# A change to a kernel

A Trainium2 kernel in raw Bass. Each change is traced through the code before it is run; then its result is given, and at the end why.

## The inputs

From the reference program:

~~~python
kernel_name = 'mk_gps_d1_gnn_r8_88f187'
~~~

The reference program's inputs, by name, type and shape:

~~~text
x: float32 [12500, 256]
src: int32 [212500]
dst: int32 [212500]
L0_gnn_weight: float32 [512, 256]
L0_gnn_bias: float32 [256]
L0_mix_Wqkv: float32 [1536, 256]
L0_mix_Wout: float32 [256, 512]
L0_mix_bout: float32 [256]
L0_ffn_W_gat: float32 [256, 16]
L0_ffn_att_src: float32 [4, 4]
L0_ffn_att_dst: float32 [4, 4]
L0_ffn_b_gat: float32 [16]
L0_ffn_ln_gamma: float32 [16]
L0_ffn_ln_beta: float32 [16]
L0_ffn_W1: float32 [4, 256, 512]
L0_ffn_b1: float32 [4, 512]
L0_ffn_W2: float32 [4, 512, 256]
L0_ffn_b2: float32 [4, 256]
L0_ffn_edge_index: int32 [2, 131072]
~~~

## The kernel

This version passes the check below. Parts that the changes do not touch are left out, as marked.

~~~python
import concourse.bass as bass
from concourse import mybir
from contextlib import ExitStack
f32 = mybir.dt.float32
i32 = mybir.dt.int32
bf16 = mybir.dt.bfloat16
ALU = mybir.AluOpType
ACT = mybir.ActivationFunctionType
AX = mybir.AxisListType
N, D = 12500, 256
NP = 125
NT = N // NP
NG = NT // 4
P = 128
EG = 212500
EF = 131072
GC = 1664
GJ = GC // P
FC = EF // P
HEADS, DH = 8, 64
INNER = HEADS * DH
NE = 4
RH = 4
ROW = 28
REC = 24
FAR = 16000.0
NEG = -1.0e30
MAGIC = 12582912.0
EPS = 1e-5
GU = 16
HU = GU // 2
SPANS = GC // GU
QUAD = 4
ID_BITS = 14
ID_MASK = (1 << ID_BITS) - 1
KEY_ONE = 1 << 30
AD_ROWS = EF + N + (P - NP) * NT
RES_ROWS = EF + 1 + P
LEVELS = 17
LANE_LEVELS = 10
W = 64
NB = FC // W
NBUF = 3
YR = 8
AR = 4
FT = 20
FG = NT // FT
NS = 2 * SPANS
MIX_AT = NT + 3
HISTS = FC // 8
POST_AT = 2 * SPANS + 4 - NT
SPANS_AT = SPANS - NT // 2
PLACES_AT = HISTS + 4
LN_TILES = -(-N // P)
LB = 14
LN_FIRST, LN_STEP = 28, 12
LN_BATCHES = LN_TILES // LB
LN_LEFT = N - (LN_TILES - 1) * P
def walk(eng, last, stages):
    on = lambda s: tuple(begin <= s - lag < end for lag, begin, end, _ in stages)
    def half(s, i):
        for works, (lag, _, _, emit) in zip(on(s), stages):
            if works:
                k = s - lag
                emit(k + i * 4, k // 2 + i * 2, k % 2, k // 2 % 2)
# ... lines 66 to 79 left out
def wait_after(eng, sem, value):
    if not (isinstance(value, int) and value <= 0):
        eng.wait_ge(sem, value)
def repeat(eng, count, body):
    with eng.If(count > 0):
        with eng.Fori(0, count) as i:
            body(i)
def to_all(row):
    return row.broadcast_to([P, row.shape[1]])
def along(a, n):
    return a.rearrange("p (m o) -> p m o", o=1).broadcast_to([a.shape[0], a.shape[1], n])
def row_of(a, n):
    return a.rearrange("(o f) -> o f", o=1).broadcast_to([NP, n])
def swaps_before(level):
    if level <= LANE_LEVELS:
        return 0
    home = LANE_LEVELS * (LANE_LEVELS + 1) // 2
    return home + sum(2 + (m - LANE_LEVELS) + LANE_LEVELS for m in range(LANE_LEVELS + 1, level))
def unit_after(b):
    t = int((b + 1) * 5.65) + 3
    return t if t % 4 < 2 else t + 4 - t % 4
def build(nc, x, src, dst, gnn_w, gnn_b, wqkv, wkv_t, wout_t, bout, w_gat, att_src, att_dst,
          b_gat, ln_g, ln_b, w1, b1, w2, b2, fedge, out):
    ctx = ExitStack()
    with ctx:
        sb = lambda name, shape, dt=f32: ctx.enter_context(nc.sbuf_tensor(name, shape, dt))
        pb = lambda name, shape, dt=f32: ctx.enter_context(nc.psum_tensor(name, shape, dt))
        sem = lambda name: ctx.enter_context(nc.semaphore(name))
        dram = lambda name, shape, dt=f32: nc.dram_tensor(name, shape, dt, kind="Internal").ap()
# ... lines 109 to 122 left out
        iota_j = sb("iota_j", [P, P])
# ... lines 124 to 130 left out
        wkv = arena[:, 4096:6144].rearrange("p (k f) -> p k f", k=2)
# ... lines 132 to 151 left out
        PS = [pb(f"PS{k}", [P, 512]) for k in range(8)]
        graph = ExitStack()
        gb = lambda name, shape, dt=f32: graph.enter_context(nc.sbuf_tensor(name, shape, dt))
# ... lines 155 to 167 left out
        flat = setup.enter_context(nc.sbuf_tensor("flat", [P, 18176], f32))[:]
        at = [0]
        def take(cols, dt=f32):
            v = flat[:, at[0]:at[0] + cols]
            at[0] += cols
            assert at[0] <= 18176
            return v if dt == f32 else v.bitcast(dt)
# ... lines 175 to 194 left out
        with nc.Block() as block:
            @block.sync
            def _(sp):
                FULL = EG // (P * P) * P * P
# ... lines 199 to 203 left out
                for t_i, a in ((gd_i, dst), (gs_i, src)):
                    sp.dma_start(t_i[:, 0:GJ - 1, :], a[0:FULL].rearrange("(j p e) -> p j e", p=P, e=P)).then_inc(s_gd, 16)
                    sp.dma_start(t_i[0:rows, GJ - 1, :], a[FULL:FULL + rows * P].rearrange("(p e) -> p e", e=P)).then_inc(s_gd, 16)
                    sp.dma_start(t_i[rows:rows + 1, GJ - 1, 0:left - rows * P],
                                 a[FULL + rows * P:EG].rearrange("(p e) -> p e", p=1)).then_inc(s_gd, 16)
                sp.dma_start(wkv, wkv_t.rearrange("(k p) f -> p k f", p=P)).then_inc(s_w, 16)
                sp.dma_start(wq, wqkv[0:INNER, :].rearrange("(k p) f -> p k f", p=P)).then_inc(s_w, 16)
                sp.dma_start(wo, wout_t.rearrange("(k p) f -> p k f", p=P)).then_inc(s_w, 16)
                sp.dma_start(wg[:], gnn_w.rearrange("(k p) f -> p k f", p=P)).then_inc(s_w, 16)
# ... lines 213 to 224 left out
            def _(pool):
                nc.gpsimd.memset(wide[:], 0.0)
                nc.gpsimd.memset(above[:], 1.0)
                nc.gpsimd.memset(ones[:], 1.0)
                nc.gpsimd.iota(iota_j[:], [[1, P]], base=0, channel_multiplier=0, allow_small_or_imprecise_dtypes=True)
                nc.gpsimd.iota(iota_p[:], [[0, 1]], base=0, channel_multiplier=1, allow_small_or_imprecise_dtypes=True)
                nc.gpsimd.iota(neg_first[:], [[-NP, NT]], base=0, channel_multiplier=0, allow_small_or_imprecise_dtypes=True)
# ... lines 232 to 239 left out
            def _(dve):
# ... lines 241 to 245 left out
                def copy_out(first, last):
                    for k in range(first, last):
                        _, to, n = turned[k]
                        dve.wait_ge(s_tr, k + 1)
                        v.tensor_copy(to, PS[k % 2][:, 0:n * P]).then_inc(s_trc, 1)
                dve.wait_ge(s_gd, 96)
                v.tensor_copy(g_f, gd_i)
# ... lines 253 to 282 left out
                def no_less(n, f):
                    f(hold[:, holds[0]:holds[0] + n])
                    holds[0] += n
# ... lines 286 to 302 left out
                dve.wait_ge(s_w, 9 * 16)
                heads = wkv.rearrange("p k (h e) -> p (k h) e", e=DH)
                v.tensor_reduce(small[:, 0:32], heads, AX.X, ALU.add)
                v.drain()
                v.tensor_scalar(small[:, 0:32], small[:, 0:32], 1.0 / DH, None, ALU.mult)
                v.drain()
                v.tensor_tensor(heads, heads, along(small[:, 0:32], DH), ALU.subtract)
                v.tensor_tensor(bias_x[:], bias_x[:], bout_b[:], ALU.add)
                v.drain()
# ... lines 312 to 319 left out
            def _(pe):
                pe.wait_ge(s_const, 2)
                pe.wait_ge(s_gf, 1)
                for k, (of, _, n) in enumerate(turned):
                    if k >= 2:
                        pe.wait_ge(s_trc, k - 1)
                    for q in range(n):
                        last = nc.tensor.transpose(PS[k % 2][:, q * P:(q + 1) * P], of[:, q, :], ident)
                    last.then_inc(s_tr, 1)
        setup.close()
        with ExitStack() as stage, nc.Block() as block:
            one = lambda name, shape, dt=f32: stage.enter_context(nc.sbuf_tensor(name, shape, dt))
            ev = lambda name: stage.enter_context(nc.semaphore(name))
# ... lines 333 to 342 left out
            AGAIN = PS[2]
# ... lines 344 to 351 left out
            def ln_rows(a, b):
                m = LB - (b == LN_BATCHES - 1)
                parts = [(a[b * LB * P:(b * LB + m) * P, :].rearrange("(j p) d -> p j d", p=P), x_all[:, b * LB:b * LB + m, :])]
                if m < LB:
                    parts.append((a[N - LN_LEFT:N, :], x_all[0:LN_LEFT, LN_TILES - 1, :]))
                return parts
            TR = PS[0:2]
# ... lines 359 to 368 left out
            def chunks_again(eng):
                return eng.value_load(gplan[0:1, SPANS:SPANS + 1], min_val=0, max_val=GC)
            def if_any(eng, count, body):
                with eng.If(count > 0):
                    body(count)
# ... lines 374 to 384 left out
                def add_again(count):
                    pool.wait_ge(s_xs, (LN_BATCHES + 1) * 16)
                    with pool.Fori(0, count) as c:
                        pool.wait_ge(s_ai, c * 16 + 16)
                        pool.sem_inc(s_gate, 1)
                        pool.indirect_dma_start(out=again_row[:, 0:D], out_offset=None, in_=xn_rows,
                                                in_offset=bass.IndirectOffsetOnAxis(ap=again_i[:, 0:1], axis=0)).then_inc(s_ar, 16)
# ... lines 392 to 408 left out
                def add_again(count):
                    with sp.Fori(0, count) as c:
                        sp.wait_ge(s_af, c + 1)
                        sp.dma_start(again_i[:], gsrc[:, bass.ds(c, 1)]).then_inc(s_ai, 16)
                    sp.wait_ge(s_af, GC + 1)
                    sp.dma_start(sum_rows[N + P:2 * N + P, :].rearrange("(t p) c -> p t c", p=NP), all_sums).then_inc(s_as, 16)
                    sp.wait_ge(s_as, 16)
                if_any(sp, chunks_again(sp), add_again)
            @block.vector
            def _(dve):
# ... lines 419 to 432 left out
                def exchange(k, bit):
                    pairs = lambda a: a.rearrange("p (a two s) -> p a two s", two=2, s=1 << bit)
                    of, to = pairs(keys[k % 2]), pairs(keys[(k + 1) % 2])
                    v.tensor_tensor(to[:, :, 0, :], of[:, :, 0, :], of[:, :, 1, :], ALU.min)
                    last = v.tensor_tensor(to[:, :, 1, :], of[:, :, 0, :], of[:, :, 1, :], ALU.max)
                    calls[0] += 1
                    return last
                def first_norm():
                    b = calls[1]
                    if b < LN_BATCHES and calls[0] >= LN_FIRST + LN_STEP * b:
                        dve.wait_ge(s_sd, b + 1)
                        v.reciprocal(rs[:, of_batch(b)], sd[:, of_batch(b)]).then_inc(s_rs, 1)
                        calls[1] += 1
                def turn(k, trip):
                    dve.wait_ge(s_ps, 2 * trip + 1)
                    v.tensor_copy(keys[(k + 1) % 2][:, 0:512], TR[0][:, :])
                    dve.wait_ge(s_ps, 2 * trip + 2)
                    v.tensor_copy(keys[(k + 1) % 2][:, 512:1024], TR[1][:, :])
                    v.drain()
# ... lines 452 to 499 left out
                v.tensor_scalar(lane[:, 0:1], node[:, FC - 1:FC], 1.0, None, ALU.add).then_inc(s_nl, 1)
                v.tensor_tensor(keep[:, 1:FC], node[:, 1:FC], node[:, 0:FC - 1], ALU.is_equal)
                v.memset(keep[:, 0:1], 0.0)
                v.tensor_scalar(free, node, node[:, 0:1], None, ALU.is_equal)
                v.drain()
                v.tensor_scalar(gap[:], keep[:], 1.0, -NEG, ALU.subtract, ALU.mult)
# ... lines 506 to 508 left out
                v.drain()
                v.tensor_tensor(lane[:, 3:4], lane[:, 2:3], node[:, 0:1], ALU.is_equal)
                v.tensor_scalar(lane[:, 4:5], lane[:, 1:2], float(FC), None, ALU.is_equal)
                v.scalar_tensor_tensor(out=lane[:, 5:6], in0=iota_p[:], scalar=float(FC), in1=lane[:, 1:2], op0=ALU.mult, op1=ALU.add)
                v.drain()
                v.tensor_tensor(lane[:, 4:5], lane[:, 4:5], lane[:, 3:4], ALU.mult)
                def add_again(count):
# ... lines 516 to 520 left out
                    with dve.Fori(0, count) as c:
                        with dve.Fori(0, NT) as t:
                            v.tensor_scalar(again_rel[:], gdst[:, bass.ds(c, 1)], neg_first[:, bass.ds(t, 1)], None, ALU.add)
                            v.drain()
                            v.tensor_scalar(again_oh[:], iota_j[:, 0:NP], again_rel[:], None, ALU.is_equal).then_inc(s_ao, 1)
                            dve.wait_ge(s_ap, c * NT + t + 1)
                            this = all_sums[:, bass.ds(t, 1), :].rearrange("p o c -> p (o c)")
# ... lines 528 to 532 left out
            def _(act):
                a = nc.scalar.activation
                for b in range(LN_BATCHES):
                    act.wait_ge(s_xa[b], 16 if b < LN_BATCHES - 1 else 32)
                    for j in range(b * LB, (b + 1) * LB):
                        a(off[:, j - b * LB, :], x_all[:, j, :], ACT.Copy, scale=-1.0 / D, accum_out=nm[:, j:j + 1])
                    act.drain()
                    for j in range(b * LB, (b + 1) * LB):
                        a(off[:, j - b * LB, :], x_all[:, j, :], ACT.Square, bias=nm[:, j:j + 1], accum_out=vs[:, j:j + 1])
                    act.drain()
                    a(sd[:, of_batch(b)], vs[:, of_batch(b)], ACT.Sqrt, bias=eps_c[:], scale=1.0 / D).then_inc(s_sd, 1)
# ... lines 544 to 558 left out
                def add_again(count):
                    with pe.Fori(0, count) as c:
                        with pe.Fori(0, NT) as t:
                            pe.wait_ge(s_ar, c * 16 + 16)
                            pe.wait_ge(s_ao, c * NT + t + 1)
                            nc.tensor.matmul(AGAIN[0:NP, 0:D + 1], again_oh[:], again_row[:], start=True, stop=True).then_inc(s_ap, 1)
                if_any(pe, chunks_again(pe), add_again)
        with ExitStack() as stage, nc.Block() as block:
            one = lambda name, shape, dt=f32: stage.enter_context(nc.sbuf_tensor(name, shape, dt))
            two = lambda name, shape, dt=f32: [one(f"{name}{u}", shape, dt) for u in range(2)]
            ev = lambda name: stage.enter_context(nc.semaphore(name))
            ring = lambda name, shape, dt=f32: [[one(f"{name}{w}{h}", shape, dt) for h in range(2)] for w in range(2)]
            rows, oh = ring("rows", [P, HU, D + 1]), ring("oh", [P, HU, P])
            rel = [one(f"rel{h}", [P, HU]) for h in range(2)]
            at_first, kept = two("at_first", [P, 1]), two("kept", [P, D + 1])
            m_in, rdeg = two("m_in", [NP, D + 1]), one("rdeg", [NP, 1])
            x_n, x_t = two("x_n", [NP, D]), two("x_t", [P, 2 * NP])
            k_sb, v_sb, sq = two("k_sb", [NP, INNER]), two("v_sb", [NP, INNER]), one("sq", [NP, 2, INNER])
            ss, rr = two("ss", [NP, 16]), two("rr", [NP, 8])
            dt_sb = one("dt_sb", [P, 4, P])
            u_sb = one("u_sb", [P, 4, D])
            cnt_s, upto, none = one("cnt_s", [NT, NP]), one("upto", [NT, NP]), one("none", [NT, NP])
            from_s, last_s, some, spare = (one(n, [NT, NP]) for n in ("from_s", "last_s", "some", "spare"))
            s_t, p_t, x_in = two("s_t", [P, 2 * NP]), two("p_t", [P, 2 * NP]), two("x_in", [NP, D])
            ssq, rstd = two("ssq", [NP, 1]), two("rstd", [NP, 1])
            gsq = one("gsq", [NP, D])
            x1, x2, x2_t = two("x1", [P, D]), two("x2", [NP, D]), two("x2_t", [P, 2 * NP])
            st6, mv, rt = two("st6", [NP, 6]), two("mv", [NP, 2]), two("rt", [NP, ROW])
            nothing = one("nothing", [P, REC])
            SUM, XT, CNT, DT, KP, VP = PS[0], PS[1], PS[2], PS[3], PS[4:6], PS[6:8]
            UP, MP = PS[4:6], PS[6]
            ST, GM, X2, H = PS[1], PS[4:6], PS[6], PS[7]
            s_ini = ev("s_ini")
            s_sp = ev("s_sp")
            s_ohr, s_used = [ev(f"s_ohr{h}") for h in range(2)], [ev(f"s_used{h}") for h in range(2)]
            s_rows = [[ev(f"s_rows{w}{q}") for q in range(GU // QUAD)] for w in range(2)]
            s_kept = ev("s_kept")
            s_ms = ev("s_ms")
            s_mean = ev("s_mean")
            s_ml = [ev(f"s_ml{u}") for u in range(2)]
            s_xl = [ev(f"s_xl{u}") for u in range(2)]
            s_turn = ev("s_turn")
            s_turnc = ev("s_turnc")
            s_ts = [ev(f"s_ts{u}") for u in range(2)]
            s_kv = ev("s_kv")
            s_sq = ev("s_sq")
            s_ss = ev("s_ss")
            s_kc = ev("s_kc")
            s_rt = ev("s_rt")
            s_vn = ev("s_vn")
            s_dt = ev("s_dt")
# ... lines 610 to 633 left out
            def _(sp):
# ... lines 635 to 638 left out
                def load(j, _, u, w):
                    sp.wait_ge(s_turn, j + 1)
                    sp.dma_start(x_n[u][:], xn_rows[bass.ds(j * NP, NP), :]).then_inc(s_xl[u], 16)
                def store_turned(j, _, u, w):
                    sp.wait_ge(s_turnc, j + 2)
                    sp.dma_start(xn_turned[bass.ds(j, 1), :, :].rearrange("o p c -> p (o c)"), x_t[u][:]).then_inc(s_ts[u], 16)
                def load_second(_, t, u, w):
                    sp.wait_ge(s_mixd, 4)
                    for e in range(NE):
                        sp.dma_start(w2_sb[:, e, :, :], w2[e].rearrange("(k p) f -> p k f", p=P)).then_inc(s_w2, 16)
                def load_first(_, t, u, w):
                    sp.wait_ge(s_ohm, 2 + 2 * HISTS)
                    for e in range(NE):
                        sp.dma_start(w1_sb[:, :, e, :], w1[e].rearrange("(k p) f -> p k f", p=P)).then_inc(s_w1, 16)
                def store_sums(s, g, h, w):
                    if h == 0:
                        sp.wait_ge(s_kept, g + 2)
                        wait_after(sp, s_ms, g * 16)
                        node = sp.value_load(gplan[0:1, bass.ds(g, 1)], min_val=0, max_val=N - 1)
                        sp.dma_start(sum_rows[bass.ds(node, P), :], kept[w][:]).then_inc(s_ms, 16)
                def load_sums(j, t, u, w):
                    sp.wait_ge(s_ms, (t + (SPANS_AT + u)) * 16)
                    wait_after(sp, s_st, j - 1)
                    sp.dma_start(m_in[u][:], sum_rows[bass.ds(base + j * NP, NP), :]).then_inc(s_ml[u], 16)
                def load_post(j, _, u, w):
                    sp.wait_ge(s_x2, j + 1)
                    if isinstance(j, int) and j < 2:
                        sp.wait_ge(s_ts[u], 16 * NT // 2)
                    sp.dma_start(x_in[u][:], x[bass.ds(j * NP, NP), :]).then_inc(s_pl[u], 16)
                    sp.dma_start(p_t[u][:], xn_turned[bass.ds(j, 1), :, :].rearrange("o p c -> p (o c)")).then_inc(s_pl[u], 16)
                def store_x1(j, _, u, w):
                    sp.wait_ge(s_x2, j + 3)
                    sp.dma_start(x1_rows[bass.ds(j, 1), :, :].rearrange("o p c -> p (o c)"), x1[u][:]).then_inc(s_x1s[u], 16)
                def store_x2(j, _, u, w):
                    sp.wait_ge(s_x2c, j + 2)
                    sp.dma_start(x2_turned[bass.ds(j, 1), :, :].rearrange("o p c -> p (o c)"), x2_t[u][:]).then_inc(s_x2s[u], 16)
                def store_rt(j, _, u, w):
                    sp.wait_ge(s_hc, j + 2)
                    sp.dma_start(route_rows[bass.ds(j * NP, NP), :], rt[u][:]).then_inc(s_rts[u], 16)
# ... lines 678 to 689 left out
            def _(pool):
                nc.gpsimd.iota(spare[:], [[1, NP]], base=EF, channel_multiplier=NP, allow_small_or_imprecise_dtypes=True).then_inc(s_sp, 1)
                for s in range(NS):
                    g, h, w = s // 2, s % 2, s // 2 % 2
                    pool.wait_ge(s_used[h], g + 1)
                    for q in range(HU):
                        pool.indirect_dma_start(out=rows[w][h][:, q, 0:D], out_offset=None, in_=xn_rows,
                                                in_offset=bass.IndirectOffsetOnAxis(ap=gsrc[:, s * HU + q:s * HU + q + 1], axis=0)
                                                ).then_inc(s_rows[w][(h * HU + q) // QUAD], 16)
                for t in range(NT):
                    pool.wait_ge(s_hc, t + 2)
                    pool.indirect_dma_start(out=ad_rows, out_offset=bass.IndirectOffsetOnAxis(ap=start_i[:, t:t + 1], axis=0),
                                            in_=ad_all[:, t, :], in_offset=None).then_inc(s_ads, 16)
            @block.vector
            def _(dve):
                v = nc.vector
                for h in range(2):
                    for w in range(2):
                        v.memset(rows[w][h][:, :, D:D + 1], 1.0)
                    v.memset(x1[h][:], 0.0)
                    v.memset(rt[h][:], 1.0)
                v.memset(nothing[:, 0:20], 0.0)
                v.memset(nothing[:, 20:REC], NEG)
                v.memset(ad_all[:], 0.0)
                v.memset(dt_sb[:], 0.0)
                v.memset(none[:], 0.0)
                v.drain()
                for w in range(2):
                    v.memset(kept[w][:], 0.0)
                v.drain()
                dve.sem_inc(s_ini, 1)
                dve.sem_inc(s_vn, 2)
                dve.sem_inc(s_x1, 1)
                dve.sem_inc(s_x2, 2)
                dve.sem_inc(s_hc, 1)
                def one_hot(s, g, h, w):
                    v.drain()
                    v.tensor_scalar(rel[h][:], gdst[:, bass.ds(s * HU, HU)], neg_node[:, bass.ds(g, 1)], None, ALU.add)
                    v.drain()
                    dve.wait_ge(s_used[h], g + 1)
                    if h == 0:
                        v.tensor_tensor(at_first[w][:], step[:, bass.ds(g, 1)], iota_p[:], ALU.is_equal)
                    for q in range(HU):
                        last = v.tensor_scalar(oh[w][h][:, q, :], iota_j[:], rel[h][:, q:q + 1], None, ALU.is_equal)
                    last.then_inc(s_ohr[h], 1)
                def mean(j, _, u, w):
                    dve.wait_ge(s_ml[u], (j - u) * 8 + 16)
                    v.tensor_scalar(rdeg[:], m_in[u][:, D:D + 1], 1.0, None, ALU.max)
                    v.drain()
                    v.reciprocal(rdeg[:], rdeg[:])
                    v.drain()
                    v.tensor_scalar(m_in[u][:, 0:D], m_in[u][:, 0:D], rdeg[:], None, ALU.mult).then_inc(s_mean, 1)
                def spread(j, _, u, w):
                    dve.wait_ge(s_sq, j + 1)
                    v.tensor_reduce(ss[u][:], sq[:].rearrange("p s (h e) -> p (s h) e", e=DH), AX.X, ALU.add).then_inc(s_ss, 1)
                def values(j, _, u, w):
                    dve.wait_ge(s_rt, j + 1)
                    v.reciprocal(ss[u][:], ss[u][:])
                    v.drain()
                    v.tensor_tensor(rr[u][:], ss[u][:, 0:8], ss[u][:, 8:16], ALU.mult)
                    v.drain()
                    dve.wait_ge(s_dt, j + 1)
                    v.tensor_tensor(v_sb[u][:].rearrange("p (h e) -> p h e", e=DH),
                                    VP[u][0:NP, :].rearrange("p (h e) -> p h e", e=DH), along(rr[u][:], DH),
                                    ALU.mult).then_inc(s_vn, 1)
                def hist(i, _, u, w):
                    for h in range(2):
                        dve.wait_ge(s_ohm, i * 2 + (h + 1))
                        for to, of, n in ((oh_hi, hi_e, NT), (oh_lo, lo_e, NP)):
                            last = v.tensor_tensor(to[:, 4 * h:4 * h + 4, :],
                                                   iota_j[:, 0:n].rearrange("p (o n) -> p o n", o=1).broadcast_to([P, 4, n]),
                                                   along(of[:, bass.ds(i * 8 + 4 * h, 4)], n), ALU.is_equal)
                        last.then_inc(s_oh, 1)
                def mixed(_, t, u, w):
                    dve.wait_ge(s_mixp, 1)
                    for lo in (0, DH):
                        last = v.tensor_scalar(dt_sb[lo:lo + DH, :, lo:lo + DH],
                                               DT[lo:lo + DH, :].rearrange("p (q d) -> p q d", q=4)[:, :, lo:lo + DH],
                                               1.0 / N, None, ALU.mult)
                    last.then_inc(s_mixd, 1)
                    for q in range(2):
                        dve.wait_ge(s_mixp, q + 2)
                        v.tensor_copy(u_sb[:, 2 * q:2 * q + 2, :], UP[q][:, :].rearrange("p (q f) -> p q f", q=2)).then_inc(s_mixd, 1)
                    dve.wait_ge(s_mixp, 4)
                    v.tensor_copy(mix[:], MP[:, :].rearrange("p (k f) -> p k f", k=2)).then_inc(s_mixd, 1)
                def places(_, t, u, w):
                    dve.wait_ge(s_plp, 1)
                    v.tensor_copy(cnt_s[:], CNT[0:NT, 0:NP])
                    v.drain()
                    v.tensor_tensor_scan(out=upto[:], data0=cnt_s[:], data1=none[:], initial=0.0, op0=ALU.add, op1=ALU.add).then_inc(s_pld, 1)
# ... lines 780 to 783 left out
                    dve.wait_ge(s_plp, 2)
                    v.tensor_copy(small[0:NT, 32:33], CNT[0:NT, 511:512])
                    v.drain()
                    v.tensor_scalar(from_s[:], from_s[:], small[0:NT, 32:33], None, ALU.add)
# ... lines 788 to 796 left out
                    dve.wait_ge(s_plp, 3)
                    v.tensor_copy(start_i[0:NP, :], CNT[0:NP, P:P + NT])
                    v.tensor_copy(end_i[0:NP, :], CNT[0:NP, P + NT:P + 2 * NT])
                def residual(j, _, u, w):
                    dve.wait_ge(s_nrm, j + 1)
                    dve.wait_ge(s_pl[u], (j - u) * 16 + 32)
                    wait_after(dve, s_x1s[u], (j - u) * 8)
                    G, MX = GM[u][0:NP, 0:D], GM[u][0:NP, D:2 * D]
# ... lines 805 to 816 left out
                def second_norm(j, _, u, w):
                    dve.wait_ge(s_std, j + 1)
                    v.reciprocal(rstd[u][:], rstd[u][:])
                    v.drain()
                    v.tensor_scalar(x2[u][:], x1[u][0:NP, :], mv[u][:, 0:1], rstd[u][:], ALU.subtract, ALU.mult).then_inc(s_x2, 1)
                def router_row(j, _, u, w):
                    dve.wait_ge(s_h, j + 1)
                    wait_after(dve, s_rts[u], (j - u) * 8)
                    v.tensor_copy(rt[u][:, 0:20].rearrange("p (h e) -> p h e", e=5)[:, :, 0:4],
                                  H[0:NP, 0:16].rearrange("p (h e) -> p h e", e=4))
                    v.tensor_copy(ad_all[0:NP, bass.ds(j, 1), :].rearrange("p o h -> p (o h)"), H[0:NP, 20:24])
                    v.tensor_copy(rt[u][:, 20:ROW], H[0:NP, 16:24]).then_inc(s_hc, 1)
# ... lines 829 to 834 left out
            def _(act):
                a = nc.scalar.activation
                act.sem_inc(s_turnc, 1)
                act.sem_inc(s_kept, 1)
                act.sem_inc(s_stc, 1)
                act.sem_inc(s_x2c, 1)
                def turn_copy(j, _, u, w):
                    act.wait_ge(s_turn, j + 3)
                    wait_after(act, s_ts[u], (j - u) * 8)
                    a(x_t[u][:], XT[:, 0:2 * NP], ACT.Copy).then_inc(s_turnc, 1)
                def keep_sums(s, g, h, w):
                    if h:
                        act.wait_ge(s_used[1], g + 3)
                        wait_after(act, s_ms, (g - 1) * 16)
                        a(kept[w][:], SUM[:, 0:D + 1], ACT.Copy).then_inc(s_kept, 1)
                def squares(j, _, u, w):
                    act.wait_ge(s_kv, j + 1)
                    wait_after(act, s_ss, j)
                    a(sq[:, 0, :], KP[u][0:NP, :], ACT.Square)
                    a(sq[:, 1, :], VP[u][0:NP, :], ACT.Square).then_inc(s_sq, 1)
                    act.wait_ge(s_dt, j + 1)
                    a(k_sb[u][:], KP[u][0:NP, :], ACT.Copy).then_inc(s_kc, 1)
                def roots(j, _, u, w):
                    act.wait_ge(s_ss, j + 1)
                    a(ss[u][:], ss[u][:], ACT.Sqrt, bias=eps_c[0:NP, :], scale=1.0 / DH).then_inc(s_rt, 1)
                def turn_mean(j, _, u, w):
                    act.wait_ge(s_st, j + 1)
                    a(s_t[u][:], ST[:, 0:2 * NP], ACT.Copy).then_inc(s_stc, 1)
                def norms(j, _, u, w):
                    act.wait_ge(s_lin, j + 1)
                    a(gsq[:], GM[u][0:NP, 0:D], ACT.Square, accum_out=ssq[u][:])
                    act.drain()
                    a(ssq[u][:], ssq[u][:], ACT.Sqrt).then_inc(s_nrm, 1)
                def std(j, _, u, w):
                    act.wait_ge(s_x1, j + 2)
                    a(rstd[u][:], mv[u][:, 1:2], ACT.Sqrt, bias=eps_c[0:NP, :]).then_inc(s_std, 1)
                def turn_x2(j, _, u, w):
                    act.wait_ge(s_x2p, j + 1)
                    wait_after(act, s_x2s[u], (j - u) * 8)
                    a(x2_t[u][:], X2[:, 0:2 * NP], ACT.Copy).then_inc(s_x2c, 1)
                walk(act, POST_AT + NT + 7, [
                    (1, 0, NS, keep_sums), (3, 0, NT, roots), (2, 0, NT, squares), (1, 0, NT, turn_copy),
                    (POST_AT + 2, 0, NT, norms), (POST_AT + 3, 0, NT, std), (POST_AT + 1, 0, NT, turn_mean), (POST_AT + 4, 0, NT, turn_x2)])
            @block.tensor
            def _(pe):
                mm = nc.tensor.matmul
                zero = lambda to, m, n, **kw: mm(to, zeros_b[:, 0:m], zeros_b[:, 0:n], **kw)
                zero(CNT[0:NT, 0:NP], NT, NP, start=True, stop=False)
                zero(DT[:, :], P, 512, start=True, stop=False)
                pe.sem_inc(s_turn, 2)
                pe.sem_inc(s_ohm, 2)
# ... lines 886 to 888 left out
                def sums(s, g, h, w):
                    if h == 0:
                        pe.wait_ge(s_kept, g + 1)
                    pe.wait_ge(s_ohr[h], g + 1)
                    for q in range(HU):
                        if q % QUAD == 0:
                            pe.wait_ge(s_rows[w][(h * HU + q) // QUAD], (g - w) * 8 * QUAD + 16 * QUAD)
                        last = mm(SUM[:, 0:D + 1], oh[w][h][:, q, :], rows[w][h][:, q, :], start=h == 0 and q == 0, stop=h == 1 and q == HU - 1)
                    if h == 0:
                        last = mm(SUM[0:1, 0:D + 1], at_first[w][:], kept[1 - w][:], start=False, stop=False)
                    last.then_inc(s_used[h], 1)
                def turn(j, _, u, w):
                    pe.wait_ge(s_xl[u], (j - u) * 8 + 16)
                    pe.wait_ge(s_turnc, j + 1)
                    for k in range(2):
                        last = nc.tensor.transpose(XT[:, k * NP:(k + 1) * NP], x_n[u][:, k * P:(k + 1) * P], ident[0:NP, 0:NP])
                    last.then_inc(s_turn, 1)
                def keys_values(j, _, u, w):
                    pe.wait_ge(s_turnc, j + 2)
                    pe.wait_ge(s_vn, j + 1)
                    wait_after(pe, s_kc, j - 1)
                    for k in range(2):
                        mm(KP[u][0:NP, :], x_t[u][:, k * NP:(k + 1) * NP], wkv[:, k, 0:INNER], start=k == 0, stop=k == 1)
                    for k in range(2):
                        last = mm(VP[u][0:NP, :], x_t[u][:, k * NP:(k + 1) * NP], wkv[:, k, INNER:2 * INNER],
                                  start=k == 0, stop=k == 1)
                    last.then_inc(s_kv, 1)
                def outer(j, _, u, w):
                    pe.wait_ge(s_kc, j + 1)
                    pe.wait_ge(s_vn, j + 3)
                    for q in range(4):
                        last = mm(DT[:, q * P:(q + 1) * P], v_sb[u][:, q * P:(q + 1) * P], k_sb[u][:, q * P:(q + 1) * P],
                                  start=False, stop=False)
                    last.then_inc(s_dt, 1)
                def count_nodes(i, _, u, w):
                    for h in range(2):
                        pe.wait_ge(s_oh, i * 2 + (h + 1))
                        for q in range(4 * h, 4 * h + 4):
                            last = mm(CNT[0:NT, 0:NP], oh_hi[:, q, :], oh_lo[:, q, :], start=False, stop=False)
                        last.then_inc(s_ohm, 1)
                def mixed(_, t, u, w):
                    zero(DT[:, :], P, 512, start=False, stop=True).then_inc(s_mixp, 1)
                    pe.wait_ge(s_mixd, 1)
                    for q in range(4):
                        last = mm(UP[q // 2][:, (q % 2) * D:(q % 2 + 1) * D], dt_sb[:, q, :], wo[:, q, :], start=True, stop=True)
                        if q % 2:
                            last.then_inc(s_mixp, 1)
                    pe.wait_ge(s_mixd, 3)
                    for k in range(2):
                        for q in range(4):
                            last = mm(MP[:, k * D:(k + 1) * D], wq[:, q, k * P:(k + 1) * P], u_sb[:, q, :], start=q == 0, stop=q == 3)
                    last.then_inc(s_mixp, 1)
                    pe.wait_ge(s_mixd, 4)
                def places(_, t, u, w):
                    zero(CNT[0:NT, 0:NP], NT, NP, start=False, stop=True).then_inc(s_plp, 1)
                    pe.wait_ge(s_pld, 1)
                    mm(CNT[0:NT, 511:512], above[0:NT, 0:NT], upto[:, NP - 1:NP], start=True, stop=True).then_inc(s_plp, 1)
                    pe.wait_ge(s_pld, 2)
                    nc.tensor.transpose(CNT[0:NP, P:P + NT], from_s[:], ident[0:NT, 0:NT])
                    nc.tensor.transpose(CNT[0:NP, P + NT:P + 2 * NT], last_s[:], ident[0:NT, 0:NT]).then_inc(s_plp, 1)
                def turn_mean(j, _, u, w):
                    pe.wait_ge(s_mean, j + 1)
                    pe.wait_ge(s_stc, j + 1)
                    for k in range(2):
                        last = nc.tensor.transpose(ST[:, k * NP:(k + 1) * NP], m_in[u][:, k * P:(k + 1) * P], ident[0:NP, 0:NP])
                    last.then_inc(s_st, 1)
                def linear(j, _, u, w):
                    G, MX = GM[u][0:NP, 0:D], GM[u][0:NP, D:2 * D]
                    pe.wait_ge(s_stc, j + 2)
                    pe.wait_ge(s_pl[u], (j - u) * 16 + 32)
                    wait_after(pe, s_x1, j)
                    for k in range(2):
                        xk = p_t[u][:, k * NP:(k + 1) * NP]
                        mm(G, xk, wg[:, k, :], start=k == 0, stop=False)
                        mm(G, s_t[u][:, k * NP:(k + 1) * NP], wg[:, 2 + k, :], start=False, stop=k == 1)
                    for k in range(2):
                        last = mm(MX, p_t[u][:, k * NP:(k + 1) * NP], mix[:, k, :], start=k == 0, stop=k == 1)
                    last.then_inc(s_lin, 1)
                def turn_x2(j, _, u, w):
                    pe.wait_ge(s_x2, j + 3)
                    pe.wait_ge(s_x2c, j + 1)
                    for k in range(2):
                        last = nc.tensor.transpose(X2[:, k * NP:(k + 1) * NP], x2[u][:, k * P:(k + 1) * P], ident[0:NP, 0:NP])
                    last.then_inc(s_x2p, 1)
                def router(j, _, u, w):
                    pe.wait_ge(s_x2c, j + 2)
                    pe.wait_ge(s_hc, j + 1)
                    for k in range(2):
                        last = mm(H[0:NP, 0:24], x2_t[u][:, k * NP:(k + 1) * NP], wr[:, k, :], start=k == 0, stop=k == 1)
                    last.then_inc(s_h, 1)
                walk(pe, POST_AT + NT + 7, [
# ... lines 980 to 983 left out
        with ExitStack() as stage, nc.Block() as block:
            one = lambda name, shape, dt=f32: stage.enter_context(nc.sbuf_tensor(name, shape, dt))
            two = lambda name, shape, dt=f32: [one(f"{name}{u}", shape, dt) for u in range(2)]
            ev = lambda name: stage.enter_context(nc.semaphore(name))
# ... lines 988 to 1017 left out
            HP, Y = PS[0:4], (PS[4:6], PS[6:8])
# ... lines 1019 to 1060 left out
            LAST = unit_after(NB - 1)
# ... lines 1062 to 1067 left out
                def load_group(g):
                    u = g % 2
                    if g >= 2:
                        sp.wait_ge(s_hp, (g - 1) * 16)
                    for i in range(4):
                        sp.dma_start(x2g[u][:, :, i, :], x2_turned[4 * g + i].rearrange("p (k n) -> p k n", k=2)).then_inc(s_x2l[u], 16)
# ... lines 1074 to 1086 left out
                def final_loads(t):
                    q = t % YR
                    if t % FT == 0:
                        k = t // FT
                        if k >= 2:
                            sp.wait_ge(s_mrg, k - 1)
                        sp.dma_start(own[k % 2][:], route_rows[t * NP:(t + FT) * NP, :].rearrange("(t p) c -> p t c", p=NP)).then_inc(s_own, 16)
                    if t >= YR:
                        sp.wait_ge(s_acc, t - YR + 1)
                    sp.dma_start(y_in[q], y_rows[t]).then_inc(s_yl[q], 16)
                    sp.dma_start(x1_in[q], x1_rows[t]).then_inc(s_yl[q], 16)
# ... lines 1098 to 1140 left out
            def _(dve):
                v = nc.vector
                by_head = lambda a: a.rearrange("p c (h e) -> p c h e", e=5)
                def leaky(a):
                    v.scalar_tensor_tensor(out=a, in0=a, scalar=0.2, in1=a, op0=ALU.mult, op1=ALU.max)
                def start_ad():
                    dve.wait_ge(s_adl, 16)
                    dve.wait_ge(s_adf, 16)
                    v.tensor_copy(ad[:, 0:1, :], ad_first[:, 24:28].rearrange("p (o h) -> p o h", o=1))
                    v.drain()
                    for h in range(RH):
                        v.tensor_tensor_scan(out=ad[:, :, h], data0=keep[:], data1=ad[:, :, h], initial=0.0, op0=ALU.mult, op1=ALU.add)
                    for u in range(2):
                        v.memset(m_run[u][:, :, 0:1], NEG)
                    v.drain()
# ... lines 1156 to 1177 left out
                def records(b):
# ... lines 1179 to 1184 left out
                    v.tensor_tensor(dd[:, 1, :, :], dd[:, 1, :, :],
                                    keep[:, at_b].rearrange("p (o c) -> p o c", o=1).broadcast_to([P, RH, W]), ALU.mult)
                    for h in range(RH):
                        last = v.tensor_tensor(msg[:, :, 5 * h:5 * h + 5], of[:, :, 5 * h:5 * h + 5], along(dd[:, 0, h, :], 5), ALU.mult)
                    last.then_inc(s_nbf, 1)
                    v.drain()
# ... lines 1191 to 1193 left out
                    last.then_inc(s_rec, 1)
                h5 = lambda a: a.rearrange("p (h o) -> p h o", o=1).broadcast_to([P, RH, 5])
                def lane_ends():
                    at_end = rec[(NB - 1) % 2][:, W - 1:W, :]
# ... lines 1198 to 1201 left out
                    v.tensor_copy(ends[:, 2:3, :], at_end[:, :, 0:20])
                    v.tensor_copy(ends[:, 3, :], lane[:, 4:5].broadcast_to([P, 20])).then_inc(s_ends, 1)
                    v.tensor_scalar(lane[:, 5:6], lane[:, 5:6], 1.0, None, ALU.subtract)
                    v.tensor_scalar(lane[:, 6:7], iota_p[:], float(EF + 1), None, ALU.add)
# ... lines 1206 to 1233 left out
                def lane_sums():
                    dve.wait_ge(s_ende, 1)
                    v.tensor_tensor(dc[:, 0, :], dc[:, 0, :], endt[:, 2, :], ALU.mult)
                    v.tensor_tensor(dc[:, 1, :], dc[:, 1, :], endt[:, 3, :], ALU.mult)
                    v.drain()
                    v.tensor_tensor_scan(out=fx[:, 1:P + 1], data0=dc[:, 1, :], data1=dc[:, 0, :], initial=0.0, op0=ALU.mult, op1=ALU.add).then_inc(s_fx, 1)
                def first_maxima():
# ... lines 1241 to 1251 left out
                    v.drain()
                    v.tensor_tensor(z4[:], z4[:], ad_first[:, 24:28].rearrange("p (o h) -> p o h", o=1).broadcast_to([P, 3, RH]), ALU.add)
                    v.drain()
                    leaky(z4[:])
                    v.drain()
                    v.tensor_tensor(d4[:], z4[:, 0:2, :], z4[:, 2:3, :].broadcast_to([P, 2, RH]), ALU.subtract).then_inc(s_fixd, 1)
                def first_records():
                    dve.wait_ge(s_fixe, 1)
                    f5 = fix[:, 0:20].rearrange("p (h e) -> p h e", e=5)
                    c5 = back[:, 1, :].rearrange("p (h e) -> p h e", e=5)
                    v.tensor_tensor(f5, f5, h5(d4[:, 0, :]), ALU.mult)
                    v.tensor_tensor(c5, c5, h5(d4[:, 1, :]), ALU.mult)
                    v.drain()
                    v.tensor_tensor(fix[:, 0:20], fix[:, 0:20], back[:, 1, :], ALU.add).then_inc(s_fixed, 1)
                def weigh(k):
                    ow, rs = own[k % 2], res[k % 2][0:NP, :, :]
                    bc = lambda a: a[:].rearrange("p (o c) -> p o c", o=1).broadcast_to([NP, FT, 16])
                    dve.wait_ge(s_own, 16 * (k + 1))
                    dve.wait_ge(s_res[k % 2], 16 * FT * (k // 2 + 1))
# ... lines 1271 to 1282 left out
                    dve.wait_ge(s_rese, k + 1)
                    wide5 = lambda a: a.rearrange("p t (h o) -> p t h o", o=1).broadcast_to([NP, FT, RH, 5])
                    v.tensor_tensor(by_head(q5[:]), by_head(rs[:, :, 0:20]), wide5(df[:, 0, :, :]), ALU.mult)
                    v.tensor_tensor(by_head(q6[:]), by_head(ow[:, :, 0:20]), wide5(df[:, 1, :, :]), ALU.mult)
# ... lines 1287 to 1327 left out
                    v.tensor_tensor(eq[:].rearrange("p t e j -> p t (e j)"), eq[:].rearrange("p t e j -> p t (e j)"),
                                    first_e[:].rearrange("p (o e) j -> p o (e j)", o=1).broadcast_to([NP, FT, 16]), ALU.mult)
                    v.tensor_tensor(sx[:], sc[:], along(m4[:], 4), ALU.subtract).then_inc(s_sx, 1)
                    v.drain()
                    v.tensor_tensor(gt[:], gt[:], eq[:], ALU.add)
# ... lines 1333 to 1344 left out
                def combine(t):
                    q = t % YR
                    dve.wait_ge(s_yl[q], (t // YR + 1) * 32)
                    if t >= AR:
                        dve.wait_ge(s_out[t % AR], (t // AR) * 16)
                    for e in range(NE):
                        if e:
                            v.drain()
                        last = v.scalar_tensor_tensor(out=acc[t % AR][:], in0=y_in[q][0:NP, e * D:(e + 1) * D], scalar=gate[:, t, e:e + 1],
                                                      in1=acc[t % AR][:] if e else x1_in[q][0:NP, :], op0=ALU.mult, op1=ALU.add)
                    last.then_inc(s_acc, 1)
# ... lines 1356 to 1444 left out
_INS = ["x", "src", "dst", "L0_gnn_weight", "L0_gnn_bias", "L0_mix_Wqkv", "kv_turned", "out_turned", "L0_mix_bout",
        "L0_ffn_W_gat", "L0_ffn_att_src", "L0_ffn_att_dst", "L0_ffn_b_gat", "L0_ffn_ln_gamma", "L0_ffn_ln_beta",
        "L0_ffn_W1", "b1_cols", "L0_ffn_W2", "L0_ffn_b2", "L0_ffn_edge_index"]
def kernel(**inputs):
# ... lines 1449 to 1457 left out
    for name in _INS:
        a = np.ascontiguousarray(given[name])
        arrays[f"in_{name}"] = a
        args.append(nc.dram_tensor(f"in_{name}", a.shape, mybir.dt.from_np(a.dtype), kind="ExternalInput").ap())
    args.append(nc.dram_tensor("out", (N, D), f32, kind="ExternalOutput").ap())
# ... lines 1463 to 1466 left out
~~~

## The check

Each version is built for the chip and then run in the instruction-level simulator with its race detector on. The run must end, and the outputs must be finite and agree with the reference within bounds. A version can fail by a data race, a semaphore race, a deadlock, NaN or inf, wrong values, a read of memory that it has not written, or a refusal by the build. The simulator fills memory that was never written with NaN and refuses most reads of bytes that still belong to an earlier tile. The race detector takes semaphore waits and drains, with what follows from them, as order. Queue order serves between TensorE's matmuls and transposes, except in the row-tile case below; on another engine it does not order a compute instruction's write after an earlier compute instruction's read, whatever the distance. It also counts as data races, when nothing orders them, two engines on one PSUM bank and 32-partition quadrant, reads included; two matmuls from different row tiles of one tiling mode into one bank and quadrant; and two Pool instructions in which different Q7 cores both read or both write the same 16 partitions, the cores being counted from each operand's start partition. A wait on an engine's compute instruction covers its earlier compute instructions. Most reads of SBUF or PSUM bytes last written under another tensor's name are refused, padding included.

## Change 1, to the kernel above

~~~diff
--- before.py
+++ after.py
@@ -588,6 +588,7 @@
             SUM, XT, CNT, DT, KP, VP = PS[0], PS[1], PS[2], PS[3], PS[4:6], PS[6:8]
             UP, MP = PS[4:6], PS[6]
             ST, GM, X2, H = PS[1], PS[4:6], PS[6], PS[7]
+            NUMBERS = PS[1][:, 2 * P:3 * P]
             s_ini = ev("s_ini")
             s_sp = ev("s_sp")
             s_ohr, s_used = [ev(f"s_ohr{h}") for h in range(2)], [ev(f"s_used{h}") for h in range(2)]
@@ -712,6 +713,7 @@
                 v.memset(nothing[:, 20:REC], NEG)
                 v.memset(ad_all[:], 0.0)
                 v.memset(dt_sb[:], 0.0)
+                v.tensor_copy(NUMBERS, iota_j[:])
                 v.memset(none[:], 0.0)
                 v.drain()
                 for w in range(2):
@@ -729,9 +731,8 @@
                     dve.wait_ge(s_used[h], g + 1)
                     if h == 0:
                         v.tensor_tensor(at_first[w][:], step[:, bass.ds(g, 1)], iota_p[:], ALU.is_equal)
-                    for q in range(HU):
-                        last = v.tensor_scalar(oh[w][h][:, q, :], iota_j[:], rel[h][:, q:q + 1], None, ALU.is_equal)
-                    last.then_inc(s_ohr[h], 1)
+                    v.tensor_tensor(oh[w][h][:], NUMBERS.rearrange("p (o n) -> p o n", o=1).broadcast_to([P, HU, P]),
+                                    along(rel[h][:], P), ALU.is_equal).then_inc(s_ohr[h], 1)
                 def mean(j, _, u, w):
                     dve.wait_ge(s_ml[u], (j - u) * 8 + 16)
                     v.tensor_scalar(rdeg[:], m_in[u][:, D:D + 1], 1.0, None, ALU.max)
@@ -757,7 +758,7 @@
                         dve.wait_ge(s_ohm, i * 2 + (h + 1))
                         for to, of, n in ((oh_hi, hi_e, NT), (oh_lo, lo_e, NP)):
                             last = v.tensor_tensor(to[:, 4 * h:4 * h + 4, :],
-                                                   iota_j[:, 0:n].rearrange("p (o n) -> p o n", o=1).broadcast_to([P, 4, n]),
+                                                   NUMBERS[:, 0:n].rearrange("p (o n) -> p o n", o=1).broadcast_to([P, 4, n]),
                                                    along(of[:, bass.ds(i * 8 + 4 * h, 4)], n), ALU.is_equal)
                         last.then_inc(s_oh, 1)
                 def mixed(_, t, u, w):
~~~

### Trace

1. The hunks, in order.
- Hunk 1 names `NUMBERS = PS[1][:, 2 * P:3 * P]`: fp32 columns 256 to 383 of `PS[1]`, all 128 partitions. `XT` and `ST` are the same tensor.
- Hunk 2 adds a VectorE copy of `iota_j` into `NUMBERS` in the start-up run, before the drains and `dve.sem_inc(s_ini, 1)`.
- Hunk 3 replaces eight `tensor_scalar` calls in `one_hot` with one `tensor_tensor` of shape [128, 8, 128] that reads `NUMBERS` and `rel[h]`, writes `oh[w][h]` and increments `s_ohr[h]` by 1.
- Hunk 4 makes `hist` read `NUMBERS[:, 0:n]` in place of `iota_j[:, 0:n]`, with n = 100 or 125.

2. Are the operands legal? The copy writes fp32, a 4-byte type, into PSUM from VectorE. Each new `tensor_tensor` has one PSUM input, and the Trainium skill, "PSUM — Partial Sum Buffer", allows VectorE at most one. `rel[h]` is SBUF; `hi_e` and `lo_e` are declared in omitted lines. `along(rel[h][:], P)` gives [128, 8, 128], matching `oh[w][h]`, and partitions come from dim 0 only. Nothing printed points to a refusal.

3. Is `NUMBERS` written before its first read, under its own name? It is a slice of tensor `PS1`, written by the new copy on VectorE. Two `v.drain()` calls follow in the start-up run, and `one_hot` opens with another, so the readers see the copy complete. The source `iota_j` was written by Pool in the first block and is already read on VectorE in the second.

4. Are the values and counts kept? The old form gave `oh[p, q, n] = (n == rel[p, q])`, and the new one compares `NUMBERS[p, n] = n` with `rel[p, q]`, which is the same. `s_ohr[h]` still rises by 1 per call, so `pe.wait_ge(s_ohr[h], g + 1)` needs 1 at g = 0 and 104 at g = 103, as before. The removed loop held no wait; `dve.wait_ge(s_used[h], g + 1)` stays above it, and the drain after the write of `rel[h]` stays too.

5. Do other users of `PS[1]` overwrite the numbers? `turn` transposes into `XT[:, k * NP:(k + 1) * NP]`, columns 0 to 124 and 125 to 249; `turn_mean` does the same into `ST`. Columns 256 to 383 are not touched. The Trainium skill, "PSUM — Partial Sum Buffer", states that a group's first matmul clears status bits and leaves data alone, so the numbers survive.

6. Do they share a bank? `PS[1]` is [128, 512] fp32, 2048 bytes a partition, the size of one bank, and eight such tensors fill the 16 KiB. `XT` uses bytes 0 to 999 and `NUMBERS` bytes 1024 to 1535 of that bank, both over all four quadrants. That page warns that disjoint columns of one bank and quadrant still collide, read against read included, and the check counts such a pair. Every VectorE read of `NUMBERS` therefore needs an order against TensorE's `turn` and ScalarE's `turn_copy`.

7. Which waits guard `XT`? `turn` waits on `s_xl[u]` and `s_turnc >= j + 1`. `turn_copy` waits on `s_turn >= j + 3` and `s_ts[u]`. With `s_turn` starting at 2 and `s_turnc` at 1: `turn(0)` needs 16 and 1 and raises `s_turn` to 3; `turn_copy(0)` needs 3 and raises `s_turnc` to 2; `turn(50)` needs 51; `turn_copy(99)` needs 102. Only TensorE, ScalarE and DMA increment these semaphores, so none names a VectorE read.

8. Can an indirect chain supply the order? `one_hot(s)` waits only on `s_used[h]`, incremented by `sums`, and TensorE waits for it through `s_ohr[h]`. Since `keep_sums` waits for `g + 3` to see `sums(g)`, `s_used` starts at 2, so the wait on `s_used[h]` in `one_hot` for g = 0 and g = 1 needs 1 and 2 and passes with no `sums` done. In general `one_hot(g)` follows `sums(g - 2)` and precedes `sums(g)`, a window of about four walk steps, in which TensorE issues one `turn` per step for 100 steps and ScalarE runs `turn_copy` at lag 1. A `turn` inside that window is ordered neither before nor after the read. The VectorE and TensorE `walk` lists and the `s_used` start-up lines are left out, so the first pair cannot be numbered.

9. `hist` has the same exposure. `s_ohm` starts at 2, so `hist(0)` needs 1 and 2 and runs free; `hist(1)` needs 3, the first half of `count_nodes(0)`. Neither `s_oh` nor `s_ohm` involves ScalarE. `one_hot` runs 208 steps and `POST_AT` is 2 × 104 + 4 − 100 = 112, so ScalarE's `turn_mean`, from step 113, also reads `ST` while VectorE still reads the bank.

10. Weighing. Legality, first write, values and counts close in steps 2 to 5, and no wait changed, so a deadlock is not expected. The remaining fault is VectorE reading bank `PS[1]` unordered against TensorE's transposes into it and ScalarE's copies out of it, from the first walk steps on. The forecast is a PSUM bank conflict reported as a data race; a refusal by the build is a distant second.

Verdict before the run: it fails with a data race (chance of passing: 4 in 100).

### Result

The version failed with a data race.

~~~text
PsumBankConflict: PSUM bank conflict (core 0): PE WRITE(PS1) and the earlier DVE READ(PS1) both use PSUM bank 1, partitions 0-31, and nothing orders them: the earlier instruction is DVE instruction #468 and engine PE is only synchronized with DVE instructions through #462.
Prior Instruction I-8370 : DVE TensorTensor out=[dt.bfloat16@oh_lo_set+500:[[1000, 128], [1, 500]]] in=[dt.float32@PS1_set+256:[[512, 128], [0, 4], [1, 125]], dt.float32@arena_set+1036:[[8192, 128], [1, 4], [0, 125]]] op=AluOpType.is_equal  update:S[s_oh]++1
Current Instruction I-10922 :  PE Matmult wait:S[s_turnc]>=1 out=[dt.float32@PS1_set:[[512, 128], [1, 125]]] in=[dt.float32@wide_set+1:[[129, 125], [1, 125]], dt.float32@x_n0_set:[[256, 125], [1, 128]]] start_tensor_calc=True stop_tensor_calc=True is_transpose=True tile_size=(128, 128) tile_position=(0, 0) 
~~~

## Trying a fix

Steps 6, 7 and 9 found it: `turn(0)`'s transpose, waiting only `s_turnc>=1`, writes bank 1; the earlier `hist` read of `PS1`+256 is DVE #468, while PE is synchronized through #462. Every bank has TensorE users here, so `NUMBERS` must name SBUF `iota_j`, without the copy.

~~~diff
--- before.py
+++ after.py
@@ -589,5 +589,5 @@
             UP, MP = PS[4:6], PS[6]
             ST, GM, X2, H = PS[1], PS[4:6], PS[6], PS[7]
-            NUMBERS = PS[1][:, 2 * P:3 * P]
+            NUMBERS = iota_j[:]
             s_ini = ev("s_ini")
             s_sp = ev("s_sp")
@@ -714,5 +714,4 @@
                 v.memset(ad_all[:], 0.0)
                 v.memset(dt_sb[:], 0.0)
-                v.tensor_copy(NUMBERS, iota_j[:])
                 v.memset(none[:], 0.0)
                 v.drain()
~~~

Both `hist` and the single `tensor_tensor` of `one_hot` then read SBUF, so VectorE no longer touches bank 1 beside `turn` and `turn_copy`. `iota_j` holds the same numbers and was already read in this block. The drain after `rel[h]` and the wait on `s_used[h]` stay, and both inputs start at partition 0. The remaining risk is a refusal of the fused shape or a fault hidden in the left-out lines; both look small. Chance of passing: 95 in 100.

The patched version passed the check.

The run confirms the cure, though not on a chip. The constant's PSUM placement is given up: hunk 2 goes, hunk 4 again reads `iota_j`, and `one_hot` keeps its single call, now with two SBUF inputs. "waiting only `s_turnc>=1`" holds for the wait printed on that transpose; `turn` first has `pe.wait_ge(s_xl[u], (j - u) * 8 + 16)`, which no VectorE read raises. "must name SBUF" is too strong: waits ordering each pair would also serve.

## Why change 1 failed

The rule that decides the case is in the message, and the Trainium skill, "PSUM — Partial Sum Buffer", agrees: two engines may not use one bank and 32-partition quadrant unordered, even at disjoint columns. Before the change `hist` and `one_hot` read `iota_j` in SBUF, outside every bank. By that page an overlap on a chip raises a collision error and colliding reads return wrong data.

The trace in hindsight. The forecast was right. Steps 6, 7 and 9 decided it, and they hold. The result settles the open pair: the reader is `hist`, covered in step 9, against the first `turn`; step 8 had put `one_hot` forward. It also settles that the build accepts the operands in PSUM.

Step 8 inferred the start value 2 of `s_used` and one `turn` per step, which only left-out lines would show, and step 9's 208 `one_hot` steps rest on the omitted VectorE list. Step 8 also went too far in calling every `turn` inside its window unordered. Waits of other stages, such as `hist` on `s_ohm`, can put a `turn` before a later `one_hot` read. The conflict with ScalarE's copies out of `PS[1]` was not reported; the patched version lacks it, as its `NUMBERS` is in SBUF.

To carry over. When a constant is parked in unused columns of a PSUM tensor, list every other engine that touches the same quadrants of that bank while the constant is in use, and find what orders each such access against the constant's write and reads; disjoint columns in one bank and quadrant give no separation.
